# A change to a kernel

A Trainium2 kernel in Tile for eight cores. Each change is traced through the code before it is run; then its result is given, and at the end why.

## The inputs

From the reference program:

~~~python
kernel_name = 'mk_conv_seq_d2_conv_nhwc512_r4_9a4b52'
~~~

The reference program's inputs, by name, type and shape, before any split over the cores:

~~~text
x: bfloat16 [8, 56, 56, 128]
L0_conv_mlp_h1_w: bfloat16 [896, 448]
L0_conv_mlp_w1_w: bfloat16 [896, 448]
L0_conv_mlp_c_w: bfloat16 [128, 128]
L0_conv_reweight_h_w: bfloat16 [128, 128]
L0_conv_reweight_w_w: bfloat16 [128, 128]
L0_conv_param_h: bfloat16 [1, 448]
L0_conv_param_w: bfloat16 [1, 448]
L1_conv_wq: bfloat16 [128, 128]
L1_conv_bq: bfloat16 [128]
L1_conv_wk: bfloat16 [128, 128]
L1_conv_bk: bfloat16 [128]
L1_conv_wv: bfloat16 [128, 128]
L1_conv_bv: bfloat16 [128]
L1_conv_wo: bfloat16 [128, 128]
L1_conv_bo: bfloat16 [128]
L1_conv_ln_gamma: bfloat16 [128]
L1_conv_ln_beta: bfloat16 [128]
L1_conv_spatial_bias: bfloat16 [59, 59]
~~~

## The kernel

This version passes the check below. Parts that the changes do not touch are left out, as marked.

~~~python
import numpy as np
import ml_dtypes
import concourse.bass as bass
import concourse.tile as tile
from concourse import mybir
from contextlib import ExitStack
BF = mybir.dt.bfloat16
F16 = mybir.dt.float16
F32 = mybir.dt.float32
ACTF = mybir.ActivationFunctionType
ALU = mybir.AluOpType
PSUM = bass.MemoryType.PSUM
ENG = mybir.EngineType
H = 56
W = 56
C = 128
NG = 8
# ... lines 18 to 23 stand in the diff
def _constants():
    t = np.arange(448)
    ke = np.arange(226, 449, 2)
    ko = np.arange(225, 449, 2)
    cst = np.zeros((512, 4, 128), np.float64)
    for grp, ks in ((0, ke), (2, ko)):
        ang = 2 * np.pi * ((np.outer(t, ks)) % 896) / 896.0
        cst[:448, grp, :NF] = np.cos(ang)
        cst[:448, grp + 1, :NF] = -np.sin(ang)
    cst = cst.reshape(4, 128, 4, 128).transpose(1, 0, 2, 3)
    n = np.arange(448)
    dst = np.zeros((NF, 4, 480), np.float64)
    for grp, ks in ((0, ke), (2, ko)):
        ang = 2 * np.pi * ((np.outer(ks, 2 * n)) % 896) / 896.0
        wgt = np.where(ks == 448, 0.5, 1.0)[:, None]
        dst[:, grp, :448] = -wgt * np.cos(ang)
        dst[:, grp + 1, :448] = wgt * np.sin(ang)
    sel = np.zeros((128, 2, 56), np.float64)
    for hh in range(2):
        for w in range(56):
            sel[hh * 64 + w, hh, w] = 1.0
    b16 = ml_dtypes.bfloat16
    fold = np.concatenate([sel[:, 0] + sel[:, 1], sel[:, 0] - sel[:, 1]], axis=1)
    ident = np.concatenate([sel[:, 0], sel[:, 1]], axis=1)
    eye = np.eye(128)
    s4 = np.zeros((128, 4))
    for i in range(4):
        s4[32 * i + 16, i] = 1.0
# ... lines 52 to 54 left out
    ssel = np.tile(np.eye(16), (8, 1))
    small = np.concatenate([fold, ident, eye, s4, hsel, ssel], axis=1)
# ... lines 57 to 62 left out
def kernel(tc, ins, outs):
    nc = tc.nc
    with ExitStack() as st:
        _body(tc, nc, ins, outs[0], st)
def _body(tc, nc, ins, out, st):
    cst_np, dst_np, small_np = _constants()
    cst_d = nc.inline_tensor(cst_np, name="dft_fwd")
    dst_d = nc.inline_tensor(dst_np, name="dft_inv")
    small_d = nc.inline_tensor(small_np, name="sel_small")
    x = ins["x"]
    xt = x.tensor if isinstance(x, bass.AP) else x
    x_off = x.offset if isinstance(x, bass.AP) else 0
    def xap(off, dims):
        return bass.AP(xt, x_off + off, dims)
    keep = st.enter_context(tc.tile_pool(name="keep", bufs=1))
    RS = W * C
    small = keep.tile([128, 404], BF, name="small")
    fold = small[:, 0:112]
    ident = small[:, 112:224]
    eye = small[:, 224:352]
    s4 = small[:, 352:356]
    hsel = small[:, 356:388]
    ssel = small[:, 388:404]
    qT = [keep.tile([128, TOK], BF, name=f"qT{g}") for g in range(2)]
    kT = [keep.tile([128, TOK], BF, name=f"kT{g}") for g in range(2)]
    vA = keep.tile([128, 24, 8, 32], BF, name="vA")
    vH = keep.tile([128, 2, 8, 32], BF, name="vH")
    x1T = keep.tile([128, TOK], BF, name="x1T")
    x1k = keep.tile([128, TOK], BF, name="x1k")
    EA = keep.tile([128, 104, 88], BF, name="EA")
# ... lines 93 to 102 stand in the diff
    lim = keep.tile([1, 2], F32, name="lim")
    nmax = keep.tile([128, 8], F32, name="nmax")
    flag = keep.tile([128, 1], mybir.dt.int32, name="flag")
# ... lines 106 to 112 stand in the diff
    l0w = pro.enter_context(tc.tile_pool(name="l0w", bufs=2))
    psm = pro.enter_context(tc.tile_pool(name="psm", bufs=1, space=PSUM))
    ps = pro.enter_context(tc.tile_pool(name="psp", bufs=6, space=PSUM))
    def bank(dt=F32, shape=(128, 512)):
        return ps.tile(list(shape), dt, name="bank", tag="bank")
    X = [l0.tile([128, 28, C], BF, name=f"X{b}") for b in range(2)]
    par = l0.tile([1, 2, 448], BF, name="par")
    cst = l0.tile([128, 4, 4, 128], F16, name="cst")
    dst = l0.tile([NF, 4, 480], F16, name="dst")
    mlpf = [l0.tile([128, 28 * C], BF, name=f"mlp{b}", tag=f"mt{b}") for b in range(2)]
    mlp = [m[:, 0 : 7 * 448].rearrange("p (a n) -> p a n", a=7) for m in mlpf]
    wsm = l0.tile([128, 3, 128], BF, name="wsm")
    brow = l0.tile([1, 2, 128], BF, name="brow")
    mlp_names = ("L0_conv_mlp_h1_w", "L0_conv_mlp_w1_w")
    def mlp_load(eng, b):
        eng.dma_start(out=mlp[b], in_=ins[mlp_names[b]][:, :].rearrange("(a p) i -> p a i", p=128))
    sb = ins["L1_conv_spatial_bias"]
    warm = l0.tile([128, 256], BF, name="warm")
    nc.vector.memset(warm[:], 0.0)
    nc.vector.memset(ones[:], 1.0)
    nc.vector.memset(zrow[:], 0.0)
    nc.vector.memset(epst[:], 1e-5)
    nc.scalar.activation(lim[:, 0:1], ones[0:1, 0:1], ACTF.Exp)
    nc.gpsimd.dma_start(
        out=frow[:, 0:59], in_=sb[:, 0:1].rearrange("a b -> b a"), allow_slow_non_contiguous=True
    )
    nc.sync.dma_start(out=small[:], in_=small_d[:, :])
    nc.scalar.dma_start(out=X[1][56:64], in_=xap(0, [[RS, 8], [C, 28], [1, C]]))
    nc.sync.dma_start(out=X[1][120:128], in_=xap(0, [[RS, 8], [C, 28], [1, C]]))
    nc.scalar.dma_start(out=X[1][0:56], in_=xap(0, [[RS, 56], [C, 28], [1, C]]))
    nc.scalar.dma_start(out=par[:, 1, :], in_=ins["L0_conv_param_w"][:, :])
    nc.sync.dma_start(out=X[1][64:120], in_=xap(28 * C, [[RS, 56], [C, 28], [1, C]]))
    nc.gpsimd.dma_start(out=X[0][120:128], in_=xap(0, [[C, 8], [RS, 28], [1, C]]))
    nc.scalar.dma_start(out=X[0][64:120], in_=xap(28 * RS, [[C, 56], [RS, 28], [1, C]]))
    nc.scalar.dma_start(out=cst[:].rearrange("p a b c -> p (a b c)"), in_=cst_d[:, :])
    nc.sync.dma_start(out=X[0][0:64], in_=xap(0, [[C, 64], [RS, 28], [1, C]]))
    nc.scalar.dma_start(out=par[:, 0, :], in_=ins["L0_conv_param_h"][:, :])
    mlp_load(nc.scalar, 1)
    nc.scalar.dma_start(out=dst[:].rearrange("p a b -> p (a b)"), in_=dst_d[:, :])
    mlp_load(nc.scalar, 0)
    def build_tables(row, tag, pool):
        fe_d = nc.dram_tensor(f"fe_{tag}", [128], BF)
        f2_d = nc.dram_tensor(f"f2_{tag}", [127, 112], BF)
        nc.sync.dma_start(out=fe_d[:].unsqueeze(0), in_=row[:])
        f2 = pool.tile([64, 112], BF, name="f2")
        nc.sync.dma_start(out=f2[:, 55:112], in_=bass.AP(fe_d, 0, [[1, 64], [1, 57]]))
        nc.vector.tensor_copy(f2[:, 0:55], f2[:, 110:55:-1])
        nc.sync.dma_start(out=bass.AP(f2_d, 63 * 112, [[112, 64], [1, 112]]), in_=f2[:])
        nc.sync.dma_start(
            out=bass.AP(f2_d, 62 * 112, [[56, 2], [-112, 63], [1, 56]]),
            in_=bass.AP(f2_d, 64 * 112, [[56, 2], [112, 63], [1, 56]]),
        )
        def f2ap(x0, y0, dims):
            return bass.AP(f2_d, (63 + x0) * 112 + 55 + y0, dims)
        for a in range(8):
            nc.sync.dma_start(
                out=EA[16 * a : 16 * a + 16], in_=f2ap(-48 - a, -47, [[1, 16], [112, 104], [1, 88]])
            )
        for a in range(16):
            nc.sync.dma_start(
# ... lines 173 to 179 stand in the diff
    for i, nm in enumerate(("L0_conv_reweight_h_w", "L0_conv_reweight_w_w", "L0_conv_mlp_c_w")):
        nc.gpsimd.dma_start(out=wsm[:, i, :], in_=ins[nm][:, :])
    for i, nm in enumerate(("L1_conv_wq", "L1_conv_wk", "L1_conv_wv")):
        nc.gpsimd.dma_start(out=wqkv[:, i, :], in_=ins[nm][:, :])
# ... lines 184 to 191 stand in the diff
    for g in range(2):
        for i in range(4):
            r0 = 64 * g + 16 * i
            nc.gpsimd.dma_start(
                out=woP[32 * i : 32 * i + 16, g, :], in_=ins["L1_conv_wo"][r0 : r0 + 16, :]
            )
    nc.gpsimd.memset(vA[:], 0.0)
    nc.gpsimd.memset(vH[:], 0.0)
    nc.gpsimd.memset(vA[:, :, :, 16:17], 1.0)
    nc.gpsimd.memset(vH[0:64, 0, :, 16:17], 1.0)
    nc.gpsimd.memset(vH[64:128, 1, :, 16:17], 1.0)
    flip = [0]
    def evac(o, i):
        flip[0] ^= 1
        if flip[0]:
            nc.vector.tensor_copy(o, i)
        else:
            nc.scalar.copy(o, i)
    Xf = [l0.tile([128, 8 * 448 + 64], BF, name=f"Xg{b}") for b in range(2)]
    Xg = [f[:, 0 : 8 * 448].rearrange("p (g t) -> p g t", g=8) for f in Xf]
    for b in range(2):
        nc.vector.memset(Xf[b][:, 8 * 448 :], 0.0)
    def regroup(b):
        for q in range(2):
            nc.vector.tensor_copy(
# ... lines 217 to 227 left out
    hsb = [(kT[1], qT[1])[b][:112, 0:1792].rearrange("p (f n) -> p f n", f=4) for b in range(2)]
    abT = l0c.tile([128, 2, 56], F32, name="abT")
    xT = l0c.tile([128, TOK], BF, name="xT")
# ... lines 231 to 239 left out
    def fold_in(b):
        for gh in range(2):
            for kt in range(4):
                rows_ = 128 if kt < 3 else 64
                p = bank()
# ... lines 245 to 256 left out
    def exp_tables():
        fe = l0.tile([1, 128], BF, name="fe")
        nc.vector.tensor_copy(frow[:, 59:128], frow[:, 58:59].to_broadcast([1, 69]))
        nc.scalar.activation(fe[:], frow[:], ACTF.Exp)
        nc.vector.tensor_reduce(lim[:, 0:1], frow[:], axis=mybir.AxisListType.X, op=ALU.max, apply_absolute_value=True)
        nc.vector.tensor_scalar(lim[:, 0:1], lim[:, 0:1], -3.9, 3.9 * 75.0, op0=ALU.mult, op1=ALU.add)
        nc.vector.tensor_scalar_max(lim[:, 0:1], lim[:, 0:1], 0.0)
        nc.vector.tensor_tensor(lim[:, 1:2], lim[:, 0:1], lim[:, 0:1], op=ALU.mult)
        build_tables(fe, "exp", l0)
    def thresholds(b):
        p = bank()
        row = par[:, b, :].rearrange("p (h g) -> p g h", g=8) if b else par[:, b, :]
        nc.tensor.matmul(p[:112, :448], lhsT=ones[:, 0:112], rhs=row, start=True, stop=True)
        nc.scalar.activation(thr[:, b, :], p[:112, :448], ACTF.Relu)
        nc.scalar.activation(thr[:, b, :], thr[:, b, :], ACTF.Square)
    def small_weights():
        for i in range(2):
            p = bank(BF, (128, 128))
            nc.tensor.transpose(p[:], wsm[:, i, :], eye)
            evac(wT[:, i, :], p[:])
        p = bank()
        nc.tensor.matmul(p[:, :128], lhsT=wsm[:, 2, :], rhs=eye, start=True, stop=False)
        nc.tensor.matmul(p[:, :128], lhsT=eye, rhs=eye, start=False, stop=True)
# ... lines 280 to 282 left out
        for i in range(2):
            nc.gpsimd.tensor_copy(
                wqk[:, i, :, :, 0:16], wqkv[:, i, :].rearrange("p (g i d) -> p g i d", g=2, i=4)
# ... lines 286 to 289 left out
        p = bank()
        for i in range(2):
            for g in range(2):
                nc.tensor.matmul(
                    p[:, 2 * i + g : 2 * i + g + 1],
                    lhsT=brp[:, i, g].rearrange("p i d -> p (i d)"),
                    rhs=ones[:, 0:1],
# ... lines 297 to 304 left out
        nc.vector.tensor_copy(bcol[:], p[:, 0:2])
        nc.vector.tensor_copy(bvc[:, :, 16:17], p[:, 2:4].unsqueeze(2))
        p = bank()
        for g in range(2):
            nc.tensor.matmul(p[0:32, 0:128], lhsT=bvc[:, g, :], rhs=woP[:, g, :], start=g == 0, stop=False)
        nc.tensor.matmul(p[0:32, 0:128], lhsT=e16[:], rhs=borow[:], start=False, stop=True)
        nc.vector.tensor_tensor(woP[0:32, 0, :], woP[0:32, 0, :], p[0:32, 0:128], op=ALU.add)
    def mlp_transpose(b):
        for nt, (n0, nn) in enumerate(NT):
            p = bank(BF, (128, 896))
            for ob in range(7):
                nc.tensor.transpose(
                    p[:, ob * 128 : ob * 128 + 128], mlpf[b][:, 448 * ob + n0 : 448 * ob + n0 + 128], eye
                )
            evac(mlpT[b][:nn, nt, :], p[:nn, :])
    def x_transpose():
        for j in range(7):
            p = bank()
# ... lines 323 to 327 left out
    def spectrum(b):
        hs = hsb[b]
        for par_i in range(2):
            pr = bank()
            pi = bank()
            for ri, pp in enumerate((pr, pi)):
# ... lines 334 to 343 left out
            nc.scalar.activation(s0[:], pr[:112, :448], ACTF.Square)
            nc.scalar.activation(s1[:], pi[:112, :448], ACTF.Square)
            nc.vector.tensor_add(s0[:], s0[:], s1[:])
            nc.vector.tensor_tensor(s1[:], s0[:], thr[:, b, :], op=ALU.is_lt)
            for ri, pp in enumerate((pr, pi)):
                nc.vector.scalar_tensor_tensor(
                    hs[:, 2 * par_i + ri, :], pp[:112, :448], 1.0 / 448.0, s1[:], op0=ALU.mult, op1=ALU.mult
                )
    def inverse(b):
        for nt, (n0, nn) in enumerate(NT):
            p = bank()
            for grp in range(4):
                nc.tensor.matmul(
                    p[:, :448],
                    lhsT=dst[:, grp, n0 : n0 + 128],
                    rhs=hsb[b][:, grp, :],
                    start=grp == 0,
# ... lines 361 to 373 left out
    def mix(b):
        tokf = (l0, l0c)[b == 0].tile([128, 28 * C], BF, name=f"tok{b}", tag=f"mt{b}")
        tok[b] = tokf[:].rearrange("p (j c) -> p j c", j=28)
        for g in range(8):
            p = bank()
            for nt, (n0, nn) in enumerate(NT):
# ... lines 380 to 389 left out
    def warmup(n, rhs):
        for _ in range(n):
            nc.tensor.matmul(pmean[0][:, : rhs.shape[1]], lhsT=warm[:, 0:128], rhs=rhs, start=True, stop=True)
    def mean_x(b):
        for j in range(28):
            nc.tensor.matmul(
                pmean[b][:, :56], lhsT=X[b][:, j, :], rhs=fold[:, 0:56], start=j == 0, stop=False,
                skip_group_check=True,
            )
    def mean_tok(b):
        for j in range(28):
            nc.tensor.matmul(
                pmean[b][:, :56], lhsT=tok[b][:, j, :], rhs=fold[:, 0:56], start=False, stop=j == 27,
                skip_group_check=True,
            )
    def mean_weights(b):
        mz = kT[0][:, 0:960].rearrange("p (t n) -> p t n", t=4)
        nc.gpsimd.memset(mz, 0.0)
        for nt, (n0, nn) in enumerate(NT):
            p = bank()
# ... lines 410 to 413 left out
            nc.scalar.copy(mz[:nn, nt, 112:128], p[:nn, 0:16])
        return mz
    def mean_rec(b, mz):
        for g in range(8):
            for nt, (n0, nn) in enumerate(NT):
                nc.tensor.matmul(
# ... lines 420 to 424 left out
                    skip_group_check=True,
                )
    def mean_close(b):
        mT = l0w.tile([128, 56], BF, name="mT", tag="mT")
        nc.vector.tensor_scalar(mT[:], pmean[b][:, :56], 1.0 / 56.0, None, op0=ALU.mult)
        pa = bank()
        nc.tensor.matmul(pa[:, :56], lhsT=wT[:, b, :], rhs=mT[:], start=True, stop=True)
        nc.scalar.copy(abT[:, b, :], pa[:, :56])
    def pre_sum(b, j, view, pb=bank):
        p = pb()
# ... lines 435 to 465 left out
    tA = l0c.tile([128, TOK], BF, name="tA", tag="u0")
    tB = l0c.tile([128, TOK], BF, name="tB", tag="u1")
    for j in range(7):
        src = pre_sum(1, j, wview)
        sc = abT[:, 0, :].rearrange("p (ww j i) -> p j i ww", ww=2, j=7)[:, j].unsqueeze(3).to_broadcast([128, 4, 2, 56])
        nc.vector.tensor_tensor(wview(tB[:], j), src, sc, op=ALU.mult)
    mix(0)
    def combine(j, src=None):
        if src is None:
            src = pre_sum(0, j, hview)
        sc = abT[:, 1, :].rearrange("p (hh j i) -> p j i hh", hh=2, j=7)[:, j].unsqueeze(3).to_broadcast([128, 4, 2, 56])
        nc.vector.tensor_tensor(hview(tA[:], j), src, sc, op=ALU.mult)
    def finish_x1(j, add, copy, edge):
        sl = slice(j * QC, j * QC + QC)
        add.tensor_tensor(x1T[:, sl], tA[:, sl], tB[:, sl], op=ALU.add)
        xv = x1T[:, sl].rearrange("p (a w) -> p a w", a=8)
        copy(
            x1k[:, 384 * j : 384 * j + 384].rearrange("p (t a b) -> p a t b", t=3, a=8),
            xv[:, :, 0:48].rearrange("p a (t b) -> p a t b", t=3)[:, :, :, ::-1],
        )
        edge(x1k[:, 2688 + 64 * j : 2752 + 64 * j].rearrange("p (a b) -> p a b", a=8), xv[:, :, 48:56][:, :, ::-1])
    def make_k(pb, j, g, copy=nc.vector.tensor_copy):
        n0, n1 = 384 * j, 384 * j + 384 if j < 7 else TOK
        p = pb()
        nc.tensor.matmul(
            p[:, : n1 - n0],
            lhsT=wqk[:, 1, g].rearrange("p i d -> p (i d)"),
            rhs=x1k[:, n0:n1],
            start=True,
# ... lines 495 to 510 stand in the diff
            kt = 3 * j + i
            nc.tensor.matmul(
                p[:, i * 128 : i * 128 + 128],
                lhsT=x1k[:, 128 * kt : 128 * kt + 128],
                rhs=wqkv[:, 2, :],
                start=True,
                stop=True,
            )
        copy(vA[:, 3 * j : 3 * j + 3, :, 0:16], p[:, :384].rearrange("p (t h d) -> p t h d", t=3, h=8))
    def make_vh(pb):
        p = pb()
        for i in range(2):
            nc.tensor.matmul(
                p[64 * i : 64 * i + 64, 0:128], lhsT=x1k[:, 3072:3136], rhs=wqkv[:, 2, :], start=True, stop=True
            )
        for i in range(2):
            nc.vector.tensor_copy(
                vH[64 * i : 64 * i + 64, i, :, 0:16],
                p[64 * i : 64 * i + 64, 0:128].rearrange("p (h d) -> p h d", h=8),
            )
    vcopy, acopy, pcopy = nc.vector.tensor_copy, nc.scalar.copy, nc.gpsimd.tensor_copy
    pre = [pre_sum(0, j, hview) for j in range(6)]
# ... lines 533 to 539 stand in the diff
    finish_x1(1, nc.vector, pcopy, pcopy)
    combine(4, pre[4])
    combine(5, pre[5])
    combine(6)
    finish_x1(2, nc.vector, pcopy, pcopy)
    for j in range(3, 7):
        finish_x1(j, nc.gpsimd if j > 3 else nc.vector, pcopy, pcopy)
    pro.close()
    att = ExitStack()
    wk = att.enter_context(tc.tile_pool(name="wk", bufs=4, reuse_waits="tile"))
    wk1 = att.enter_context(tc.tile_pool(name="wk1", bufs=2, reuse_waits="tile"))
    pS = att.enter_context(tc.tile_pool(name="pS", bufs=2, space=PSUM, reuse_waits="tile"))
# ... lines 552 to 575 stand in the diff
        if kt < 21:
            hb, wc_ = kt // 3, kt % 3
# ... lines 578 to 583 stand in the diff
    def score(n):
# ... lines 585 to 591 stand in the diff
                for x_, kt in enumerate(kts):
                    nc.tensor.matmul(
                        sp[:, u, nq * x_ : nq * x_ + nq],
                        lhsT=kT[g][32 * i : 32 * i + 32, 128 * kt : 128 * kt + 128],
                        rhs=qT[g][32 * i : 32 * i + 32, q0 : q0 + nq],
                        start=True,
# ... lines 598 to 621 stand in the diff
            while v < nu and grp[v][:3] == grp[u][:3]:
# ... lines 623 to 642 stand in the diff
        pm_of[n] = pm
    def po_tile(b, g):
# ... lines 645 to 666 stand in the diff
                        lhsT=vA[:, kt, 4 * g + i, :],
                        rhs=pm[:, u, nq * x_ : nq * x_ + nq],
                        start=g == 0 and kt == 0,
# ... lines 670 to 690 stand in the diff
            inc = cc.remote_dma_broadcast_einops(every[:], stage, remote_sem=recv, repeat="R p f -> S p R f")
            cc.wait_inc(recv, inc, acquire=[every[:]])
        nc.sync.dma_start(
# ... lines 694 to 802 stand in the diff
    def norms(j, pb):
        sl = slice(j * QC, j * QC + QC)
        tiles = (qT[0], qT[1], kT[0], kT[1])
        sq = wk1.tile([128, 4, QC], BF, name="sq", tag="sq", bufs=1)
        for t, src in enumerate(tiles):
            nc.vector.tensor_tensor(sq[:, t, :], src[:, sl], src[:, sl], op=ALU.mult)
            yield 1
        yield 2
        p = pb()
        for t in range(4):
            nc.tensor.matmul(p[32 * t : 32 * t + 32, :QC], lhsT=hsel, rhs=sq[:, t, :], start=True, stop=True)
        nc.vector.tensor_reduce(nmax[:, j : j + 1], p[:, :QC], axis=mybir.AxisListType.X, op=ALU.max)
        yield 1
    def raise_flag():
        nm = wk1.tile([128, 1], BF, name="nm", bufs=1)
        nc.vector.tensor_reduce(nm[:], nmax[:, 0:7], axis=mybir.AxisListType.X, op=ALU.max)
        yield 1
        p = spare(0)()
        nc.tensor.matmul(p[0:1, 0:128], lhsT=nm[:], rhs=eye, start=True, stop=True)
        row = wk1.tile([1, 128], F32, name="row", bufs=1)
        nc.vector.tensor_copy(row[:], p[0:1, 0:128])
        yield 2
        top = wk1.tile([1, 2], F32, name="top", bufs=1)
        fl1 = wk1.tile([1, 8], BF, name="fl1", bufs=1)
        nc.vector.tensor_tensor(row[:, 0:64], row[:, 0:64], row[:, 64:128], op=ALU.mult)
        nc.vector.tensor_reduce(top[:, 0:1], row[:, 0:64], axis=mybir.AxisListType.X, op=ALU.max)
        nc.vector.tensor_tensor(top[:, 1:2], top[:, 0:1], lim[:, 1:2], op=ALU.is_lt)
        nc.vector.tensor_scalar(
            fl1[:], top[:, 1:2].to_broadcast([1, 8]), -1.0, 1.0, op0=ALU.mult, op1=ALU.add
        )
        yield 2
        p = spare(0)()
        nc.tensor.matmul(p[:, 0:8], lhsT=ones[:, 0:128], rhs=fl1[:], start=True, stop=True)
        fl = wk1.tile([128, 8], BF, name="fl", bufs=1)
        nc.vector.tensor_copy(fl[:], p[:, 0:8])
        yield 2
        fla = wk1.tile([128, 8, 8], BF, name="fla", bufs=1)
        with tc.collective(replica_groups=[list(range(8))], shared_outs=[fla[:]], sems=1) as cc:
            (recv,) = cc.sems
            inc = cc.remote_dma_broadcast_einops(fla[:], fl[:], remote_sem=recv, repeat="R p f -> S p R f")
            cc.wait_inc(recv, inc, acquire=[fla[:]])
        fl2 = wk1.tile([128, 8], F32, name="fl2", bufs=1)
        nc.gpsimd.tensor_copy(fl2[:], fla[:, :, 0])
        for w in (4, 2, 1):
            nc.gpsimd.tensor_tensor(fl2[:, 0:w], fl2[:, 0:w], fl2[:, w : 2 * w], op=ALU.add)
        nc.gpsimd.tensor_copy(flag[:], fl2[:, 0:1])
# ... lines 849 to 875 stand in the diff
            yield from norms(b + 1, spare(0))
            if b + 1 == HB:
                yield from raise_flag()
        return run
    def start_finish(b, g):
        q0, nq = blocks[b]
        jobs.append(
# ... lines 883 to 889 stand in the diff
        todo = [lambda b: make_v(b, 0, vcopy)]
        for j in range(1, 8):
            todo.append(lambda b, j=j: make_k(b, j, 0))
            todo.append(lambda b, j=j: make_v(b, j, vcopy))
        for n, item in enumerate(todo):
            item(spare(n % 2))
# ... lines 896 to 902 stand in the diff
            yield 3
        make_vh(pb)
        yield 3
    active = []
    def tick():
        while jobs:
            active.append([0, jobs.pop(0)])
        for e in list(active):
            if e[0] > 0:
                e[0] -= 1
                if e[0] > 0:
                    continue
            try:
                e[0] = next(e[1])
            except StopIteration:
                active.remove(e)
    MD = 8
    def delay(n):
        return max(0, MD - max(0, n - 20) // 5)
    def guarded():
        with ExitStack() as es:
            gp = es.enter_context(tc.tile_pool(name="gp", bufs=1))
            gw = es.enter_context(tc.tile_pool(name="gw", bufs=2))
            gS = es.enter_context(tc.tile_pool(name="gS", bufs=4, space=PSUM))
            gO = es.enter_context(tc.tile_pool(name="gO", bufs=1, space=PSUM))
            f4 = gp.tile([1, 128], BF, name="f4")
            nc.vector.tensor_scalar(f4[:], frow[:], 4.0, None, op0=ALU.mult)
            build_tables(f4, "raw", gp)
            stages = gp.tile([128, NCHUNK, 512], BF, name="stages")
            one = gp.tile([128, 128], BF, name="one")
            shift = gp.tile([128, QC], BF, name="shift")
            nc.vector.memset(one[:], 1.0)
            nc.vector.memset(shift[:], 0.0)
            with tc.For_i(0, NCHUNK, 1) as c:
                cols = bass.ds(c * QC, QC)
                drow = bass.ds(c * 8, 56)
                qc = [gp.tile([128, QC], BF, name=f"qc{g}") for g in range(2)]
                xc = gp.tile([128, QC], BF, name="xc")
# ... lines 941 to 943 left out
                for g in range(2):
                    nc.vector.tensor_copy(qc[g][:], qT[g][:, cols])
                nc.vector.tensor_copy(xc[:], x1T[:, cols])
                nc.vector.tensor_copy(ta[:], EA[:, drow, :])
                nc.vector.tensor_copy(tb[:], EB[:, drow, :])
                nc.vector.tensor_copy(th[:], EH[0:64, bass.ds(c * 8, 8), :])
# ... lines 950 to 957 left out
                def scores(g, i, kt, shift=None):
                    r = 128 if kt < 24 else 64
                    p = gS.tile([128, 512], F32, name="gs", tag="gs")
                    nc.tensor.matmul(
                        p[:r, :QC],
                        lhsT=kT[g][32 * i : 32 * i + 32, 128 * kt : 128 * kt + r],
# ... lines 964 to 967 left out
                    nc.tensor.matmul(p[:r, :QC], lhsT=eye[:r, :r], rhs=biases(kt), start=False, stop=shift is None)
                    if shift is not None:
                        nc.tensor.matmul(p[:r, :QC], lhsT=one[:, 0:r], rhs=shift, start=False, stop=True)
# ... lines 971 to 973 left out
                for g in range(2):
                    po = gO.tile([128, 512], F32, name="gpo", tag=f"gpo{g}")
                    for i in range(4):
                        top = gw.tile([128, QC], F32, name="top", tag="top")
                        for kt in range(25):
                            r, p = scores(g, i, kt)
                            if kt == 0:
                                nc.vector.tensor_copy(top[:], p[:, :QC])
                            else:
                                nc.vector.tensor_tensor(top[:r], top[:r], p[:r, :QC], op=ALU.max)
                        tob = gw.tile([128, QC], BF, name="tob", tag="tob")
                        nc.vector.tensor_copy(tob[:], top[:])
                        pm_ = misc()
                        for t in range(4):
                            nc.tensor.matmul(
                                pm_[:112, 128 * t : 128 * t + 128],
                                lhsT=tob[:, 112 * t : 112 * t + 112],
                                rhs=eye,
# ... lines 992 to 1001 left out
                        nc.vector.tensor_scalar(m4[:], m4[:], -1.0, None, op0=ALU.mult)
                        pn = misc()
                        for t in range(4):
                            nc.tensor.matmul(
                                pn[0:1, 112 * t : 112 * t + 112],
                                lhsT=m4[:, t : t + 1],
                                rhs=eye[:112, :112],
# ... lines 1009 to 1011 left out
                        nc.vector.tensor_copy(shift[0:1, :], pn[0:1, :QC])
                        for kt in range(25):
                            r, p = scores(g, i, kt, shift[:])
                            pe = gw.tile([128, QC], BF, name="pe", tag="pe")
                            nc.scalar.activation(pe[:r], p[:r, :QC], ACTF.Exp, scale=0.25)
                            vv = vA[:, kt, 4 * g + i, :] if kt < 24 else vH[0:64, 0, 4 * g + i, :]
                            nc.tensor.matmul(
                                po[32 * i : 32 * i + 32, :QC],
# ... lines 1020 to 1023 left out
                                skip_group_check=True,
                            )
                    for _ in finish(
                        0, g, QC, po, gw, misc, xc, tuple,
                        lambda stage: nc.vector.tensor_copy(
                            stages[:, bass.ds(c, 1), :], stage.unsqueeze(1)
# ... lines 1030 to 1032 left out
            for c in range(NCHUNK):
                gather_out(QC * c, QC, stages[:, c, :], gw)
    jobs.append(produce())
# ... lines 1036 to 1058 left out
~~~

## The check

Each version is built for the chip and then run in the instruction-level simulator with its race detector on. The run must end, and the outputs must be finite and agree with the reference within bounds. A version can fail by a data race, a semaphore race, a deadlock, NaN or inf, wrong values, a read of memory that it has not written, or a refusal by the build. The simulator fills memory that was never written with NaN and refuses most reads of bytes that still belong to an earlier tile. Tile gives a tile its slot at its first write; tiles of one tag take their slots in the order in which the code first writes them, while other ready work may be reordered; a deadlock over slots is found when the kernel is built.

## Change 1, to the kernel above

~~~diff
--- before.py
+++ after.py
@@ -18,6 +18,7 @@
 NF = 112
 TOK = H * W
 QC = 448
+QW = 504
 NCHUNK = TOK // QC
 def input_shard_spec():
     return {"x": (("core_a", "core_b", "hbm"), None, None, None)}
@@ -93,10 +94,10 @@
     EB = keep.tile([128, 104, 56], BF, name="EB")
     EH = keep.tile([128, 56, 56], BF, name="EH")
     woP = keep.tile([128, 2, 128], BF, name="woP")
-    gam = keep.tile([112, 128], BF, name="gam")
-    bet = keep.tile([112, 128], BF, name="bet")
+    gam = keep.tile([128, 128], BF, name="gam")
+    bet = keep.tile([128, 128], BF, name="bet")
     zrow = keep.tile([1, 512], BF, name="zrow")
-    epst = keep.tile([112, 1], F32, name="epst")
+    epst = keep.tile([128, 1], F32, name="epst")
     borow = keep.tile([1, 128], BF, name="borow")
     ones = keep.tile([1, 448], BF, name="ones")
     frow = keep.tile([1, 128], BF, name="frow")
@@ -106,7 +107,7 @@
     wqk = keep.tile([128, 2, 2, 4, 32], BF, name="wqk")
     wqkv = keep.tile([128, 3, 128], BF, name="wqkv")
     bcol = keep.tile([128, 2], F32, name="bcol")
-    neghalf = keep.tile([112, 4], F32, name="neghalf")
+    neghalf = keep.tile([128, 4], F32, name="neghalf")
     l0c = st.enter_context(tc.tile_pool(name="l0c", bufs=1))
     pro = ExitStack()
     l0 = pro.enter_context(tc.tile_pool(name="l0", bufs=1))
@@ -173,7 +174,7 @@
                 out=EB[8 * a : 8 * a + 8], in_=f2ap(-48 - a, -55, [[1, 8], [112, 104], [1, 56]])
             )
         for a in range(16):
-            off = -48 - a if a < 8 else -44 - (a - 8)
+            off = -48 - a % 8
             nc.sync.dma_start(
                 out=EH[8 * a : 8 * a + 8], in_=f2ap(off, -55, [[1, 8], [112, 56], [1, 56]])
             )
@@ -184,8 +185,8 @@
     nc.gpsimd.dma_start(out=brow[:, 0, :], in_=ins["L1_conv_bq"][:].unsqueeze(0))
     nc.gpsimd.dma_start(out=borow[:], in_=ins["L1_conv_bo"][:].unsqueeze(0))
     nc.gpsimd.dma_start(out=brow[:, 1, :], in_=ins["L1_conv_bv"][:].unsqueeze(0))
-    nc.gpsimd.dma_start(out=gam[:], in_=ins["L1_conv_ln_gamma"][:].partition_broadcast(112))
-    nc.gpsimd.dma_start(out=bet[:], in_=ins["L1_conv_ln_beta"][:].partition_broadcast(112))
+    nc.gpsimd.dma_start(out=gam[:], in_=ins["L1_conv_ln_gamma"][:].partition_broadcast(128))
+    nc.gpsimd.dma_start(out=bet[:], in_=ins["L1_conv_ln_beta"][:].partition_broadcast(128))
     nc.gpsimd.memset(neghalf[:], -0.5)
     nc.gpsimd.memset(wqk[:], 0.0)
     nc.gpsimd.memset(woP[:], 0.0)
@@ -495,16 +496,16 @@
             stop=True,
         )
         copy(kT[g][:, n0:n1], p[:, : n1 - n0])
-    def make_q(pb, j, g, on_act=False):
-        sl = slice(j * QC, j * QC + QC)
+    def make_q(pb, q0, nq, g, on_act=False):
+        sl = slice(q0, q0 + nq)
         p = pb()
         nc.tensor.matmul(
-            p[:, :448], lhsT=wqk[:, 0, g].rearrange("p i d -> p (i d)"), rhs=x1T[:, sl], start=True, stop=True
+            p[:, :nq], lhsT=wqk[:, 0, g].rearrange("p i d -> p (i d)"), rhs=x1T[:, sl], start=True, stop=True
         )
         if on_act:
-            nc.scalar.activation(qT[g][:, sl], p[:, :448], ACTF.Identity, bias=bcol[:, g : g + 1])
+            nc.scalar.activation(qT[g][:, sl], p[:, :nq], ACTF.Identity, bias=bcol[:, g : g + 1])
         else:
-            nc.vector.tensor_scalar_add(qT[g][:, sl], p[:, :448], bcol[:, g : g + 1])
+            nc.vector.tensor_scalar_add(qT[g][:, sl], p[:, :nq], bcol[:, g : g + 1])
     def make_v(pb, j, copy):
         p = pb()
         for i in range(3):
@@ -533,7 +534,7 @@
     combine(0, pre[0])
     combine(1, pre[1])
     finish_x1(0, nc.vector, vcopy, acopy)
-    make_q(bank, 0, 0, True)
+    make_q(bank, 0, QC, 0, True)
     make_k(bank, 0, 0, acopy)
     combine(2, pre[2])
     combine(3, pre[3])
@@ -552,24 +553,21 @@
     pO = att.enter_context(tc.tile_pool(name="pO", bufs=1, space=PSUM, reuse_waits="tile"))
     def spare(g):
         return lambda: pO.tile([128, 512], F32, name="pmisc", tag=f"po{g}")
-    blocks = [(QC * b, QC) for b in range(NCHUNK - 1)]
-    blocks += [(TOK - QC, QC // 2), (TOK - QC // 2, QC // 2)]
-    HB = NCHUNK - 1
+    blocks = [(0, QC)] + [(QC + QW * b, QW) for b in range(5)] + [(QC + 5 * QW, QW // 3)]
+    HB = len(blocks) - 1
     units = []
     for b, (_, nq) in enumerate(blocks):
-        w = QC // nq
+        w = QW // nq
         full = [[(b, g, tuple(range(kt, kt + w)), i) for kt in range(0, 24, w) for i in range(4)] for g in range(2)]
         edge = [(b, 2, (24,), i) for i in range(4)]
-        units += [full[0], edge if b <= HB else [], full[1]]
+        units.append(full[0] + edge + full[1])
     steps = []
-    lead = sum(units[: 3 * HB], [])
-    for part in [lead] + units[3 * HB :]:
+    for part in [units[0], sum(units[1:], [])]:
         steps += [part[n : n + 3] for n in range(0, len(part), 3)]
     po_of = {}
     ctx_of = {}
     pm_of = {}
     jobs = []
-    pmh = wk1.tile([128, 4, QC], BF, name="pmh", bufs=1)
     def window(kt, b):
         q0, nq = blocks[b]
         r0, nr = q0 // 56, nq // 56
@@ -578,6 +576,8 @@
             dh = r0 - 8 * hb + 48
             dw = 32 - 16 * wc_
             return EA[:, dh : dh + nr, dw : dw + 56]
+        if kt == 24:
+            return EH[:, r0 : r0 + nr, :]
         dh = r0 - 16 * (kt - 21) + 48
         return EB[:, dh : dh + nr, :]
     pr_of = {}
@@ -585,7 +585,8 @@
         grp = steps[n]
         nu = len(grp)
         sp = pS.tile([128, 3, 512], F32, name="sp", tag="sp")
-        pr = pr_of[n] = wk.tile([128, 3, QC], BF, name="pr", tag="pr", bufs=11)
+        pr = pr_of[n] = wk.tile([128, 3, QW], BF, name="pr", tag="pr", bufs=11)
+        wide = QC if grp[0][0] == 0 else QW
         for u, (b, g, kts, i) in enumerate(grp):
             q0, nq = blocks[b]
             if g < 2:
@@ -598,24 +599,21 @@
                         stop=True,
                     )
             else:
-                for gg in range(2):
-                    for hf in range(2):
+                for x_ in range(QW // nq):
+                    for gg in range(2):
                         nc.tensor.matmul(
-                            sp[64 * hf : 64 * hf + 64, u, 224 * gg : 224 * gg + 224],
+                            sp[64 * gg : 64 * gg + 64, u, nq * x_ : nq * x_ + nq],
                             lhsT=kT[gg][32 * i : 32 * i + 32, 3072:3136],
-                            rhs=qT[gg][32 * i : 32 * i + 32, q0 + 224 * hf : q0 + 224 * hf + 224],
+                            rhs=qT[gg][32 * i : 32 * i + 32, q0 : q0 + nq],
                             start=True,
                             stop=True,
                         )
-        nc.scalar.activation(pr[:, :nu, :], sp[:, :nu, :QC], ACTF.Exp, scale=0.25)
+        nc.scalar.activation(pr[:, :nu, :wide], sp[:, :nu, :wide], ACTF.Exp, scale=0.25)
     def weigh(n):
         grp = steps[n]
         nu = len(grp)
         pr = pr_of.pop(n)
-        if grp[0][:2] == (HB, 2):
-            pm = pmh[:, grp[0][3] : grp[0][3] + nu, :]
-        else:
-            pm = wk.tile([128, 3, QC], BF, name="pm", tag="pm", bufs=5)
+        pm = wk.tile([128, 3, QW], BF, name="pm", tag="pm", bufs=5)
         u = 0
         while u < nu:
             v = u
@@ -623,20 +621,12 @@
                 v += 1
             b, g, kts, _ = grp[u]
             nq = blocks[b][1]
-            if g < 2:
-                for x_, kt in enumerate(kts):
-                    sl = slice(nq * x_, nq * x_ + nq)
-                    nc.vector.tensor_tensor(
-                        pm[:, u:v, sl].rearrange("p u (r w) -> p u r w", w=56),
-                        pr[:, u:v, sl].rearrange("p u (r w) -> p u r w", w=56),
-                        window(kt, b).unsqueeze(1).to_broadcast([128, v - u, nq // 56, 56]),
-                        op=ALU.mult,
-                    )
-            else:
+            for x_ in range(len(kts)):
+                sl = slice(nq * x_, nq * x_ + nq)
                 nc.vector.tensor_tensor(
-                    pm[:, u:v, :].rearrange("p u (x r w) -> p (u x) r w", x=2, r=4),
-                    pr[:, u:v, :].rearrange("p u (x r w) -> p (u x) r w", x=2, r=4),
-                    EH[:, 8 * b : 8 * b + 4, :].unsqueeze(1).to_broadcast([128, 2 * (v - u), 4, 56]),
+                    pm[:, u:v, sl].rearrange("p u (r w) -> p u r w", w=56),
+                    pr[:, u:v, sl].rearrange("p u (r w) -> p u r w", w=56),
+                    window(kts[x_] if g < 2 else 24, b).unsqueeze(1).to_broadcast([128, v - u, nq // 56, 56]),
                     op=ALU.mult,
                 )
             u = v
@@ -645,22 +635,11 @@
         if (b, g) not in po_of:
             po_of[(b, g)] = pO.tile([128, 512], F32, name="po", tag=f"po{g}")
         return po_of[(b, g)]
-    def edge_values(b, i, gg, hf, cols, src, start, stop):
-        nc.tensor.matmul(
-            po_tile(b, gg)[32 * i : 32 * i + 32, cols],
-            lhsT=vH[:, hf, 4 * gg + i, :],
-            rhs=src[:, 224 * gg : 224 * gg + 224],
-            start=start,
-            stop=stop,
-            skip_group_check=True,
-        )
     def back(n):
         pm = pm_of.pop(n)
         for u, (b, g, kts, i) in enumerate(steps[n]):
             nq = blocks[b][1]
             if g < 2:
-                if b > HB and g == 1 and kts[0] == 0:
-                    edge_values(b, i, 1, 1, slice(0, nq), pmh[:, i, :], True, False)
                 for x_, kt in enumerate(kts):
                     nc.tensor.matmul(
                         po_tile(b, g)[32 * i : 32 * i + 32, :nq],
@@ -670,21 +649,23 @@
                         stop=g == 1 and kt == 23,
                         skip_group_check=True,
                     )
-                if b > HB and g == 0 and kts[-1] == 23:
-                    edge_values(b, i, 0, 1, slice(0, nq), pmh[:, i, :], False, True)
-                if kts[-1] == 23 and i == 3 and (g == 1 or b > HB):
-                    start_finish(b, g)
+                if kts[-1] == 23 and i == 3 and g == 1:
+                    start_finish(b, 1)
             else:
                 for gg in range(2):
-                    for hf in range(QC // 224 if b < HB else 1):
-                        edge_values(
-                            b, i, gg, hf, slice(224 * hf, 224 * hf + 224), pm[:, u, :],
-                            gg == 1 and hf == 0, gg == 0 and (hf == 1 or b == HB),
-                        )
+                    nc.tensor.matmul(
+                        po_tile(b, gg)[32 * i : 32 * i + 32, :nq],
+                        lhsT=vH[:, gg, 4 * gg + i, :],
+                        rhs=pm[:, u, :nq],
+                        start=gg == 1,
+                        stop=gg == 0,
+                        skip_group_check=True,
+                    )
                 if i == 3:
                     start_finish(b, 0)
     def gather_out(q0, nq, stage, pool):
-        nt = nq // 112
+        nt = -(-nq // 128)
+        R = nq // nt
         every = pool.tile([128, 8, 128 * nt], BF, name="every", tag=f"every{nt}", bufs=2 if nt == 4 else 1)
         with tc.collective(replica_groups=[list(range(8))], shared_outs=[every[:]], sems=1) as cc:
             (recv,) = cc.sems
@@ -694,109 +675,115 @@
             out=bass.AP(
                 out.tensor if isinstance(out, bass.AP) else out,
                 q0 * C,
-                [[128 * nt, 112], [TOK * C, 8], [1, 128 * nt]],
+                [[128 * nt, R], [TOK * C, 8], [1, 128 * nt]],
             ),
-            in_=every[:112],
+            in_=every[:R],
         )
     def stage_tile(pool, nt):
         stage = pool.tile([128, 128 * nt], BF, name="stage", tag=f"stage{nt}")
-        nc.gpsimd.memset(stage[96:128, :], 0.0)
+        nc.gpsimd.memset(stage[64:128, :], 0.0)
         return stage[:]
     def project(o, ctx, g, t, start, stop, skip=False):
-        nc.tensor.matmul(o, lhsT=ctx[:, t :: ctx.shape[1] // 112], rhs=woP[:, g, :], start=start, stop=stop, skip_group_check=skip)
+        nc.tensor.matmul(o, lhsT=ctx[:, t :: -(-ctx.shape[1] // 128)], rhs=woP[:, g, :], start=start, stop=stop, skip_group_check=skip)
     def finish(b, g, nq, po, pool, spare, xs, after, gather_out, last=None):
-        nt = nq // 112
-        gap = 2 if b < HB - 1 else 1
+        nt = -(-nq // 128)
+        R = nq // nt
+        every_t = 1 if b < HB - 1 else 2
         tail = last is not None and g == 1
-        cr = pool.tile([128, QC], BF, name="cr", tag="cr")[:, :nq]
+        cr = pool.tile([128, QW], BF, name="cr", tag="cr")[:, :nq]
         if tail:
-            nc.vector.tensor_copy(cr[:, :112], po[:, :112])
-            nc.scalar.copy(cr[:, 112:], po[:, 112:nq])
+            nc.vector.tensor_copy(cr[:, :R], po[:, :R])
+            nc.scalar.copy(cr[:, R:], po[:, R:nq])
         else:
             nc.vector.tensor_copy(cr, po[:, :nq])
         yield 3
         pd = spare()
         for t in range(nt):
             nc.tensor.matmul(
-                pd[:112, 4 * t : 4 * t + 4], lhsT=cr[:, 112 * t : 112 * t + 112], rhs=s4, start=True, stop=True
-            )
-        rf = pool.tile([112, 16], F32, name="rf", tag="rf")[:, : 4 * nt]
-        nc.vector.reciprocal(rf, pd[:112, : 4 * nt])
-        rc = pool.tile([112, 16, 32], BF, name="rc", tag="rc")
-        nc.vector.tensor_copy(rc[:, : 4 * nt], rf.unsqueeze(2).to_broadcast([112, 4 * nt, 32]))
+                pd[:R, 4 * t : 4 * t + 4], lhsT=cr[:, R * t : R * t + R], rhs=s4, start=True, stop=True
+            )
+        rf = pool.tile([128, 16], F32, name="rf", tag="rf")[:R, : 4 * nt]
+        nc.vector.reciprocal(rf, pd[:R, : 4 * nt])
+        rc = pool.tile([128, 16, 32], BF, name="rc", tag="rc")
+        nc.vector.tensor_copy(rc[:R, : 4 * nt], rf.unsqueeze(2).to_broadcast([R, 4 * nt, 32]))
         yield 3
         pb = spare()
         for t in range(nt):
             nc.tensor.matmul(
-                pb[:, 112 * t : 112 * t + 112],
-                lhsT=rc[:, 4 * t : 4 * t + 4].rearrange("p i d -> p (i d)"),
-                rhs=eye[:112, :112],
+                pb[:, R * t : R * t + R],
+                lhsT=rc[:R, 4 * t : 4 * t + 4].rearrange("p i d -> p (i d)"),
+                rhs=eye[:R, :R],
                 start=True,
                 stop=True,
             )
-        cn = pool.tile([128, QC], BF, name="cn", tag=f"cn{g}")[:, :nq]
+        cn = pool.tile([128, QW], BF, name="cn", tag=f"cn{g}")[:, :nq]
         nc.vector.tensor_tensor(cn, cr, pb[:, :nq], op=ALU.mult)
         ctx_of[(b, g)] = cn
-        yield 3
+        yield 3 if b < HB - 1 else 2
         if g == 0:
             yield from after()
             return
-        stt = pool.tile([112, 4, 6], F32, name="stt", tag="stt")
-        mv = pool.tile([112, 4, 2], F32, name="mv", tag="mv")
-        rstd = pool.tile([112, 4], F32, name="rstd", tag="rstd")
-        y = pool.tile([112, 4, 128], F32, name="y", tag="y", bufs=1)
+        stt = pool.tile([128, 4, 6], F32, name="stt", tag="stt")
+        mv = pool.tile([128, 4, 2], F32, name="mv", tag="mv")
+        rstd = pool.tile([128, 4], F32, name="rstd", tag="rstd")
+        y = pool.tile([128, 4, 128], F32, name="y", tag="y", bufs=1)
         if tail:
             pj, stage = last
             for t in range(nt):
-                project(pj[:112, 128 * t : 128 * t + 128], cn, 1, t, False, True, True)
+                project(pj[:R, 128 * t : 128 * t + 128], cn, 1, t, False, True, True)
             for t in range(nt):
-                nc.vector.bn_stats(stt[:, t, :], pj[:112, 128 * t : 128 * t + 128])
-                nc.vector.bn_aggr(mv[:, t, :], stt[:, t, :])
-            nc.scalar.activation(rstd[:, :nt], mv[:, :nt, 1], ACTF.Sqrt, bias=epst[:])
+                nc.vector.bn_stats(stt[:R, t, :], pj[:R, 128 * t : 128 * t + 128])
+                nc.vector.bn_aggr(mv[:R, t, :], stt[:R, t, :])
+            nc.scalar.activation(rstd[:R, :nt], mv[:R, :nt, 1], ACTF.Sqrt, bias=epst[:R])
             for t in range(nt):
                 nc.vector.scalar_tensor_tensor(
-                    y[:, t, :], pj[:112, 128 * t : 128 * t + 128], mv[:, t, 0:1], gam[:],
+                    y[:R, t, :], pj[:R, 128 * t : 128 * t + 128], mv[:R, t, 0:1], gam[:R],
                     op0=ALU.subtract, op1=ALU.mult,
                 )
                 if t == nt - 1:
-                    nc.vector.reciprocal(rstd[:, :nt], rstd[:, :nt])
+                    nc.vector.reciprocal(rstd[:R, :nt], rstd[:R, :nt])
             for t in range(nt):
                 nc.vector.scalar_tensor_tensor(
-                    stage[:112, 128 * t : 128 * t + 128], y[:, t, :], rstd[:, t : t + 1], bet[:],
+                    stage[:R, 128 * t : 128 * t + 128], y[:R, t, :], rstd[:R, t : t + 1], bet[:R],
                     op0=ALU.mult, op1=ALU.add,
                 )
             gather_out(stage)
             return
         pj = spare()
         for t in range(nt):
-            o = pj[:112, 128 * t : 128 * t + 128]
+            o = pj[:R, 128 * t : 128 * t + 128]
             project(o, ctx_of[(b, 0)], 0, t, True, False)
             project(o, cn, 1, t, False, False)
             nc.tensor.matmul(o, lhsT=xs[:, t::nt], rhs=eye, start=False, stop=True)
-            yield gap
-        rs = pool.tile([112, 4, 128], F32, name="rs", tag="rs", bufs=1)
-        nc.vector.tensor_copy(rs[:, :nt].rearrange("p t c -> p (t c)"), pj[:112, : 128 * nt])
+            if every_t == 1:
+                yield 2
+            elif t % 2 == 1:
+                yield 1
+        rs = pool.tile([128, 4, 128], F32, name="rs", tag="rs", bufs=1)
+        nc.vector.tensor_copy(rs[:R, :nt].rearrange("p t c -> p (t c)"), pj[:R, : 128 * nt])
         yield 2
         for t in range(nt):
-            nc.vector.bn_stats(stt[:, t, :], rs[:, t, :])
-            nc.vector.bn_aggr(mv[:, t, :], stt[:, t, :])
-            yield 1
-        nc.gpsimd.tensor_scalar(rstd[:, :nt], mv[:, :nt, 1], 1e-5, None, op0=ALU.add)
-        nc.gpsimd.tensor_tensor(rstd[:, :nt], rstd[:, :nt], neghalf[:, :nt], op=ALU.pow)
+            nc.vector.bn_stats(stt[:R, t, :], rs[:R, t, :])
+            nc.vector.bn_aggr(mv[:R, t, :], stt[:R, t, :])
+            if t % every_t == every_t - 1:
+                yield 1
+        nc.gpsimd.tensor_scalar(rstd[:R, :nt], mv[:R, :nt, 1], 1e-5, None, op0=ALU.add)
+        nc.gpsimd.tensor_tensor(rstd[:R, :nt], rstd[:R, :nt], neghalf[:R, :nt], op=ALU.pow)
         yield 3
         for t in range(nt):
             nc.vector.tensor_scalar(
-                y[:, t, :], rs[:, t, :], mv[:, t, 0:1], rstd[:, t : t + 1], op0=ALU.subtract, op1=ALU.mult
-            )
-            yield 1
+                y[:R, t, :], rs[:R, t, :], mv[:R, t, 0:1], rstd[:R, t : t + 1], op0=ALU.subtract, op1=ALU.mult
+            )
+            if t % every_t == every_t - 1:
+                yield 1
         nc.gpsimd.tensor_tensor(
-            y[:, :nt], y[:, :nt], gam[:].unsqueeze(1).to_broadcast([112, nt, 128]), op=ALU.mult
+            y[:R, :nt], y[:R, :nt], gam[:R].unsqueeze(1).to_broadcast([R, nt, 128]), op=ALU.mult
         )
         stage = stage_tile(pool, nt)
         nc.gpsimd.tensor_tensor(
-            stage[:112].rearrange("p (t c) -> p t c", t=nt),
-            y[:, :nt],
-            bet[:].unsqueeze(1).to_broadcast([112, nt, 128]),
+            stage[:R].rearrange("p (t c) -> p t c", t=nt),
+            y[:R, :nt],
+            bet[:R].unsqueeze(1).to_broadcast([R, nt, 128]),
             op=ALU.add,
         )
         gather_out(stage)
@@ -849,27 +836,27 @@
     last_of = []
     def open_last(b):
         q0, nq = blocks[b]
-        nt = nq // 112
+        nt = -(-nq // 128)
+        R = nq // nt
         xs = x1T[:, q0 : q0 + nq]
         pj = spare(0)()
         last_of.extend((pj, stage_tile(wk1, nt)))
         nc.tensor.matmul(
-            pj[:112, : 128 * nt], lhsT=ones[:, 0:112], rhs=zrow[:, : 128 * nt], start=True, stop=False,
+            pj[:R, : 128 * nt], lhsT=ones[:, 0:R], rhs=zrow[:, : 128 * nt], start=True, stop=False,
             skip_group_check=True,
         )
         for t in range(nt):
-            o = pj[:112, 128 * t : 128 * t + 128]
+            o = pj[:R, 128 * t : 128 * t + 128]
             nc.tensor.matmul(o, lhsT=xs[:, t::nt], rhs=eye, start=False, stop=False, skip_group_check=True)
             project(o, ctx_of[(b, 0)], 0, t, False, False, True)
             yield 1
     def after_half(b):
         def run():
-            if b > HB:
+            if b == HB:
                 yield from open_last(b)
-            if b >= HB:
                 return
             for g in range(2):
-                make_q(spare(0), b + 1, g)
+                make_q(spare(0), *blocks[b + 1], g)
                 yield 3
             if b == 1:
                 yield from norms(0, spare(0))
@@ -883,7 +870,7 @@
             finish(
                 b, g, nq, po_of.pop((b, g)), wk1, spare(g), x1T[:, q0 : q0 + nq], after_half(b),
                 lambda stage: gather_out(q0, nq, stage, wk1),
-                last_of if b > HB else None,
+                last_of if b == HB else None,
             )
         )
     def early():
@@ -896,7 +883,7 @@
             yield
     def produce():
         pb = spare(1)
-        make_q(pb, 0, 1)
+        make_q(pb, 0, QC, 1)
         yield 3
         for j in (7, 0, 1, 2, 3, 4, 5, 6):
             make_k(pb, j, 1)
~~~

### Trace

1. Hunks in order.
 - QW=504 is added. gam, bet, epst and neghalf grow to 128 partitions.
 - EH offsets change to -48 - a % 8, so its upper half repeats the lower.
 - gam and bet are broadcast to 128.
 - make_q takes (q0, nq).
 - blocks, HB, units and steps are rebuilt, and pmh is dropped.
 - window gains kt 24. score uses pr of width QW, a `wide` Exp, and edge scores with the two head groups on partition halves.
 - weigh has one loop. back has new edge matmuls, and edge_values goes.
 - gather_out, stage_tile, project and finish use nt=ceil(nq/128) and R=nq//nt, with new yields.
 - open_last, after_half, start_finish and produce follow.

2. Blocks: (0,448), then 448, 952, 1456, 1960, 2464 with 504, then (2968,168). The end is 3136 = TOK. HB = 6, as before. w = 504//nq = 1, 1, 3, and 24/3 = 8 groups. Unit counts are 196 for blocks 0 to 5 and 32+4+32 = 68 for block 6.

3. Does Exp read unwritten PSUM? Block 0 is its own part: 66 steps, the last with one unit, wide=448, and every unit writes 448 columns. In the second part wide=504: blocks 1 to 5 write 504, and block 6 writes 3*168=504. Block 6's edge unit has kts=(24,), but `for x_ in range(QW // nq)` writes all three copies on both 64-row halves. Units 978, 979 (block 5) and 980 (block 6) share a step, all 504 wide. Each unit has its own 2 KiB bank, and 504 fp32 fit in 512. Repeated start=True on disjoint columns clears only has_written bits, not data, as the Trainium skill's PSUM page states, and nothing accumulates there. Closed.

4. weigh on that edge unit runs `range(len(kts))` = 1 trip, writing pm columns 0:168; back reads `pm[:, u, :nq]`, the same columns. Grouping by grp[:3] separates blocks and kts. Full units of block 6 write 0:504 in three trips and read them with the same slices.

5. Edge meaning. Scores put gg=0 on rows 0-63 and gg=1 on rows 64-127. `lhsT=vH[:, gg, 4 * gg + i, :]`: vH slot 0 holds V and the 1.0 column on rows 0-63, slot 1 on rows 64-127, and the rest is memset 0. So the other group's rows add zero times a finite value. EH row p=8a+b needs offset -48-a for both halves, since both now see the same queries; the diff gives this. make_vh already fills both halves.

6. EH index: r0+nr reaches 53+3=56. EA: dh at most 53+48, end 104; at least 0-48+48=0. EB: end 104, minimum 16. With nr=9 the last 504 block has r0=44, end 53. In bounds.

7. Accumulation: po0 starts at kt==0; po1 starts at the edge with start=gg==1, before any g=1 full unit, since units are full0, edge, full1. Each i owns quadrant i, so one start does not clear another's bits. po0's edge is the last write before start_finish(b,0).

8. make_q(bank,0,QC,0,True) and make_q(pb,0,QC,1) cover 0:448; `*blocks[b + 1]` supplies q0,nq. Does norms(j) read unwritten qT? At after_half(b), queries exist up to 448+504(b+1), against the need 448(b+2). At b=5 all 3136 exist, and norms(6) needs 2688:3136. norms 0 to 6 all run, and raise_flag follows b+1==6.

9. finish shapes: nq 448 gives nt 4, R 112; 504 gives 4, 126; 168 gives 2, 84. pb spans 504 columns. rc[:R] against eye[:R,:R] puts token R*t+p back in column R*t+p. Strided ctx[:, t::nt] yields R tokens, and the output address q0+p*nt+t matches. gam, bet, epst and neghalf are written on 128 partitions and read on [:R]. GpSimd touches only SBUF here. In guarded, R is 112 with the old strides.

10. stage: memset of 64:128, then rows 0:R written. R is 84, 112 or 126, all above 64, so all 128 rows the broadcast reads are defined. Overlapping writes on rows 64:R come later in program order, and Tile orders them.

11. Slot deadlock on po1, bufs=1: is block 6's po1 first written before finish(5,1) has written its pj? Units 979 and 980 are in step 326. The job starts there: cr at 326, pd 329, pb 332, pj t 0,1 at 334, t 2,3 at 335, rs copy at 336. Block 6's edge begins at unit 1012, step 337. The job wins by one step. If the first tick falls one iteration after the back, the copy falls in 337, still fine if ticks precede backs, which is the very order that would cause that delay. The main loop is left out; delay(n) is 0 by n=60, so one step per tick is what the printed lines suggest.

12. po0: block 5's edge ends in step 294; pd 297, pb 300, make_q 302 and 305, norms matmul 314, flag matmuls 316 and 320, copied at once. Block 6's po0 starts at 326. Its queries are written at 302 and 305, well before its scores unless lookahead exceeds about 20 steps.

13. Last: block 6's edge ends in step 338; finish(6,0) reaches open_last at 346, projections at 346 and 347. finish(6,1) starts at 349 and unpacks last_of at 355. Its pd and pb use po1, while pj holds po0. The zero matmul with start covers 84 rows by 256 columns before accumulation. Closed.

14. Earlier blocks: finish(b,1) places its rs copy at 3+3+3+8=17 ticks against about 32 steps to the next edge. finish(1,0) with two norms runs near 9+6+7+7=29 ticks with the last spare write near 28, under 32. These spacings are unchanged.

15. Removed pmh: no printed line still names it. Every tile's first write still precedes its read.

16. Space: pr grows 11*3*56*2=3696, pm 5*336=1680, cr and cn 6*112=672, and pmh returns 3584. Net +2464 bytes before padding. keep sums to about 93,296; pr and pm are 48,384 before padding; wk1 is near 40,500; the printed l0c tiles are 26,432. That is near 208,600 against about 212,992 usable, with some l0c lines left out, so the total cannot be closed and remains the doubt.

17. No fault follows from the printed lines. The riskiest access is block 6's first po1 write, closed by the shorter yields for b >= HB-1 that put the rs copy at 336 before 337. The forecast is a pass, with space for the larger pr and pm and the one-step slot margin as the remaining risks.

Verdict before the run: it passes the check (chance of passing: 80 in 100).

### Result

The version passed the check.

## Why change 1 passed

A near version deadlocked:

~~~text
concourse.bass_interp.DeadlockException: Deadlock detected!
Tile po_6812 (needed by I-6813, InstMatmult from kernel.py::662) is waiting for a slot of tag 'po1' of pool 'pO' (bufs=1); all of that tag's slots are held by pmisc_6754.
If the tiles on a line above must be live at the same time, raise bufs= for their tag or give some of them another tag.
Core 0, ins I-6814, InstMatmult from kernel.py::662 deadlocked waiting for instruction I-6813, InstMatmult from kernel.py::662 to start in instruction I-6814
Core 0, ins I-6815, InstMatmult from kernel.py::662 deadlocked waiting for instruction I-6814, InstMatmult from kernel.py::662 to start in instruction I-6815
[cut]
~~~

From that version to this one (the hunks that bear on the fault; 4 others are left out):

~~~diff
--- before.py
+++ after.py
@@ -695,5 +689,4 @@
         nt = -(-nq // 128)
         R = nq // nt
-        gap = 2 if b < HB - 1 else 1
         every_t = 1 if b < HB - 1 else 2
         tail = last is not None and g == 1
@@ -727,5 +720,5 @@
         nc.vector.tensor_tensor(cn, cr, pb[:, :nq], op=ALU.mult)
         ctx_of[(b, g)] = cn
-        yield 3
+        yield 3 if b < HB - 1 else 2
         if g == 0:
             yield from after()
@@ -763,5 +756,8 @@
             project(o, cn, 1, t, False, False)
             nc.tensor.matmul(o, lhsT=xs[:, t::nt], rhs=eye, start=False, stop=True)
-            yield gap
+            if every_t == 1:
+                yield 2
+            elif t % 2 == 1:
+                yield 1
         rs = pool.tile([128, 4, 128], F32, name="rs", tag="rs", bufs=1)
         nc.vector.tensor_copy(rs[:R, :nt].rearrange("p t c -> p (t c)"), pj[:R, : 128 * nt])
~~~

The weak point is tag `po1`, with `bufs=1`. `finish(5,1)` keeps its `pj` there until the `rs` copy, and block 6's edge is the next first write of that tag.

Counting steps within the second part, block 5's last g=1 unit is 979, step 326. Block 6's first edge unit is 1012, step 337. At one tick per step, `cr` falls at 326, `pd` at 329 and `pb` at 332. `yield 3 if b < HB - 1 else 2` puts projections t=0,1 at 334. `elif t % 2 == 1: yield 1` puts t=2,3 at 335 and the `rs` copy at 336, one step before the edge.

In the near version `yield 3` and `yield gap` with gap 1 give projections at 335, 336, 337 and 338, and the copy at 339. The edge matmul, at 337 if that version groups its steps as this one does, then asks for `po1` while accesses to `pj` are still to be written behind it. The message agrees: `po_6812` waits for `po1`, held by `pmisc_6754`, likely that `pj`, and later matmuls queue behind I-6813.

The rule comes from the code and the message: one slot, taken in written order, with its release behind the waiter. The near version's unit and step lines are not among the printed hunks, so unit 1012 and step 337 are counted from this version only.

On a chip. No chip run of this version is shown, and a pass in the simulator leaves that open.

The trace in hindsight. The forecast was right. Step 11 decided it: 336 against 337 recounts correctly, and the near version, whose yields put the copy at 339, deadlocked on that tag.

Step 13 is false in one number: "unpacks last_of at 355". `finish(6,1)` has `cr` at 349, `pd` at 352 and `pb` at 355; the later `yield 2` puts the unpacking at 357. The order after `open_last` at 346 and 347 stands.

Step 11 guessed one step per tick and the place of the tick, since the main loop is left out. Step 12's lookahead and step 16's space sum rested on left-out lines too. The pass settles that the space fits and that the slot order builds.

To carry over. When the last block is shortened or generator yields change, count steps from a one-slot tile's first write to its last read. Compare that with the step where the next tile of the tag is first written.
